# A change to a kernel

A Trainium2 kernel in raw Bass. Each change is traced through the code before it is run; then its result is given, and at the end why.

## The inputs

From the reference program:

~~~python
kernel_name = 'mk_gnn_preln_d4_gnn_r8_1b7988'
~~~

The reference program's inputs, by name, type and shape:

~~~text
x: float32 [6250, 128]
src: int32 [106250]
dst: int32 [106250]
edge_attr_128: float32 [106250, 128]
L0_gnn_W: float32 [128, 128]
L0_gnn_a: float32 [256]
L1_gnn_W1_w: float32 [128, 128]
L1_gnn_W1_b: float32 [128]
L1_gnn_W2_w: float32 [128, 128]
L1_gnn_W2_b: float32 [128]
L1_gnn_Watt_w: float32 [128, 128]
L1_gnn_Watt_b: float32 [128]
L1_gnn_a: float32 [256, 1]
L2_gnn_W_pre: float32 [128, 128]
L2_gnn_b_pre: float32 [128]
L2_gnn_W_conv: float32 [3, 128, 128]
L2_gnn_b_conv: float32 [3, 128]
L2_gnn_W_upd: float32 [3, 256, 128]
L2_gnn_b_upd: float32 [3, 128]
L3_gnn_W_f: float32 [384, 128]
L3_gnn_b_f: float32 [128]
L3_gnn_W_s: float32 [384, 128]
L3_gnn_b_s: float32 [128]
~~~

## The kernel

This version passes the check below. Parts that the changes do not touch are left out, as marked.

~~~python
from contextlib import ExitStack
import concourse.bass as bass
from concourse import mybir
F32 = mybir.dt.float32
BF16 = mybir.dt.bfloat16
I32 = mybir.dt.int32
ALU = mybir.AluOpType
ACT = mybir.ActivationFunctionType
AX = mybir.AxisListType
RMAX = bass.bass_isa.ReduceOp.max
P = 128
N = 6250
E = 106250
D = 128
BLKS = -(-N // P)
TAIL = N - (BLKS - 1) * P
NB = BLKS + 3
# ... lines 18 to 21 left out
PADKEY = BLKS * P
U = 4
RING = 4
ARING = 10
TILES = 880
BATCHES = TILES // U
PITCH = TILES + 1
ROWS = -(-E // P)
CHUNKS = -(-TILES // P)
# ... lines 31 to 37 stand in the diff
SR = 4
# ... lines 39 to 44 stand in the diff
    def peeled(s):
        if load is None:
            step(s, s % ring)
        else:
            step(s, s % ring, load.words(s, 1)[0] if load.lag <= s < count + load.lag else None)
    head = head or -(-max(lag, 1) // ring)
    for s in range(head * ring):
        peeled(s)
    if count > head * ring:
        with eng.Fori(head, count // ring) as i:
            words = load.words(i * ring, ring) if load else None
            for r in range(ring):
                step(i * ring + r, r, *([words[r]] if load else []))
    for s in range(count, count + lag):
        peeled(s)
class BlockWords:
    def __init__(self, nc, eng, table, lag):
        self.nc, self.eng, self.table, self.lag = nc, eng, table, lag
    def words(self, s, n):
        return self.nc.values_load_multi_w_load_instructions(
            self.table[0:1, bass.ds(s - self.lag, n)], engines=[self.eng.engine], min_val=0, max_val=0x3F3F3F3F,
            skip_runtime_bounds_check_because="a word holds four numbers below 64")[1]
    def blocks(self, word):
        return [self.nc.s_assert_within(
            self.eng.snap((word >> (8 * k)) & 63), 0, BLKS - 1,
            skip_runtime_bounds_check_because="a tile's block is counted over BLKS - 1 blocks") for k in range(U)]
def past(s, lag):
    return not isinstance(s, int) or s >= lag
def within(s, count):
    return not isinstance(s, int) or s < count
def hold_wait(eng, passed):
    eng.sem_inc(passed, 1)
def gnn(nc, io, out):
    with ExitStack() as ctx:
        def sb(name, shape, dt=F32):
            return ctx.enter_context(nc.sbuf_tensor(name, shape, dt))
# ... lines 81 to 83 left out
        def sem(name):
            in_use.append(nc.alloc_semaphore(name=name))
            return in_use[-1]
        def release():
            nc.clear_and_free_semaphores(list(in_use))
            in_use.clear()
            nc.all_engine_barrier()
        slab_x = sb("slab_x", [P, SLAB])
        slab_h = sb("slab_h", [P, SLAB])
# ... lines 93 to 107 stand in the diff
        ones = sb("ones", [P, P])
        stats = sb("stats", [P, 4, NB])
        by_src = {"idx": sb("src_idx", [P, TILES], I32), "lo": sb("src_lo", [P, TILES]),
                  "words": sb("src_words", [1, BATCHES], I32), "same": sb("src_same", [P, TILES])}
# ... lines 112 to 117 stand in the diff
        sorted_dst = dram("sorted_dst", [P, PITCH * REC])
        pairs = dram("pairs", [ROWS + 1, 2 * P], I32)
        tab0 = dram("tab0", [NB * P, W_ATT])
        tab1 = dram("tab1", [NB * P, W_ATT])
        tab2 = [dram(f"tab2_{n}", [NB * P, D]) for n in range(3)]
        tab3 = dram("tab3", [NB * P, 2 * D])
        weights, biases = {}, {}
        for name, width in (("l0", W_ATT), ("l1", W_ATT), ("l1w2", D), ("pre", D), ("td", 2 * D), ("ts", 2 * D),
                            ("edge", 2 * D)) + tuple((f"{k}{n}", D) for n in range(3) for k in ("agg", "own")):
# ... lines 127 to 130 left out
        def constants():
            made = sem("c_made")
            with nc.Block() as block:
                @block.gpsimd
                def _(pool):
                    pool.memset(ident[:], 0.0).then_inc(made, 1)
# ... lines 137 to 141 left out
                    pool.iota(part[:], pattern=[[0, 1]], base=0, channel_multiplier=1,
                              allow_small_or_imprecise_dtypes=True)
                    pool.wait_ge(made, 4)
                    pool.affine_select(out=ident[:], in_=ident[:], compare_op=ALU.not_equal, fill=1.0, base=0,
                                       pattern=[[-1, P]], channel_multiplier=1).then_inc(made, 1)
                    pool.affine_select(out=tri[:], in_=tri[:], compare_op=ALU.is_gt, fill=0.0, base=0,
                                       pattern=[[1, P]], channel_multiplier=-1).then_inc(made, 1)
                @block.vector
# ... lines 150 to 158 stand in the diff
            return {"record": home[:, 0:COLS * REC].rearrange("p (c w) -> p c w", w=REC),
                    "slot": home[:, COLS * REC:COLS * (REC + 1)].bitcast(I32),
                    "key": col(0).bitcast(I32), "nbr": col(1).bitcast(I32), "blk": col(2), "mask": col(3),
                    "scan": col(4), "pos": col(5), "int": col(6).bitcast(I32), "int2": col(7).bitcast(I32),
                    "mask2": col(6), "scan2": col(7)}
        cnt = sb("cnt", [P, 64])
        base = sb("base", [P, 64])
        start = sb("start", [P, 4])
        start_i = sb("start_i", [P, 2], I32)
        bucket = sb("bucket", [P, 8])
        part = sb("part", [P, 1])
# ... lines 170 to 173 left out
        def place_edges(tag, key_in, nbr_in, home, table, order, with_loops, scatter_of=None):
            v = sort_views(home)
            loaded, ready, chain = sem(f"{tag}_loaded"), sem(f"{tag}_ready"), sem(f"{tag}_chain")
            counted, placed, summed = sem(f"{tag}_counted"), sem(f"{tag}_placed"), sem(f"{tag}_summed")
            picked = sem(f"{tag}_picked")
            cleared, masked, passed = sem(f"{tag}_cleared"), sem(f"{tag}_masked"), sem(f"{tag}_passed")
            listed, numbered = sem(f"{tag}_listed"), sem(f"{tag}_numbered")
# ... lines 181 to 185 left out
            with ExitStack() as local, nc.Block() as block:
# ... lines 187 to 191 left out
                def _(sp):
# ... lines 193 to 221 left out
                    sp.dma_start(table[:, 0:TILES * REC], fill).then_inc(cleared, 16)
                    sp.wait_ge(cleared, 16)
                @block.vector
                def _(dve):
                    count = [0]
                    def link(ins):
                        count[0] += 1
                        ins.then_inc(chain, 1)
                        dve.wait_ge(chain, count[0])
# ... lines 231 to 249 left out
                        link(dve.tensor_tensor(v["mask"], v["key"], v["nbr"], ALU.is_equal))
                        link(dve.scalar_tensor_tensor(rec[:, :, 2], v["mask"], -1000.0, rec[:, :, 1],
                                                      ALU.mult, ALU.add))
# ... lines 253 to 263 left out
                    def count_step(s, r):
                        if past(s, 2):
                            dve.wait_ge(masked, s - 1)
                        dve.tensor_scalar(v[("mask", "pos")[r]], v["blk"], lane[:, bass.ds(s, 1)], 0.0,
                                          ALU.is_equal, ALU.add, accum_out=cnt[:, bass.ds(s, 1)]).then_inc(masked, 1)
# ... lines 269 to 294 left out
                    dve.tensor_tensor(start[0:BUCKETS, 0:1], number(4), number(1), ALU.mult).then_inc(counted, 1)
# ... lines 296 to 313 left out
                                      start[0:BUCKETS, 1:2], None, ALU.is_ge)
                    dve.tensor_scalar(v["mask"][0:BUCKETS, 0:TILES - COLS], tile_no[0:BUCKETS, COLS:TILES],
                                      start[0:BUCKETS, 1:2], None, ALU.is_ge).then_inc(counted, 1)
                    dve.wait_ge(summed, 5 if with_loops else 4)
                    link(dve.tensor_copy(base[:, 0:BUCKETS], bas[:, 0:BUCKETS]))
                    tb = rows2[:, 0:TILES]
                    dve.tensor_copy(tb[:, 0:512], til[:, 0, :])
                    link(dve.tensor_copy(tb[:, 512:TILES], til[:, 1, 0:TILES - 512]))
# ... lines 322 to 331 stand in the diff
                    for k in range(1, U):
                        link(dve.tensor_single_scalar(quad[:, :, k], quad[:, :, k], 8 * k, ALU.logical_shift_left))
                        link(dve.tensor_tensor(order["words"][:, :], order["words"][:, :], quad[:, :, k],
                                               ALU.bitwise_or))
                    def place_pair(i):
                        done = i * 6 + BUCKETS
                        pair = [(i * 2 + u, v[("mask", "mask2")[u]], v[("scan", "scan2")[u]]) for u in range(2)]
                        for u, (b, mask, scan) in enumerate(pair):
# ... lines 340 to 343 left out
                        for u, (b, mask, scan) in enumerate(pair):
                            dve.wait_ge(masked, done + 1 + u)
                            dve.tensor_tensor_scan(scan, mask, mask, base[:, bass.ds(b, 1)],
                                                   ALU.add, ALU.max).then_inc(masked, 1)
                        for u, (b, mask, scan) in enumerate(pair):
                            dve.wait_ge(masked, done + 3 + 2 * u)
                            hold_wait(dve, passed)
                            dve.copy_predicated(v["pos"], mask.bitcast(I32), scan).then_inc(masked, 1)
# ... lines 352 to 360 left out
                def _(pe):
# ... lines 362 to 381 left out
                    pe.wait_ge(counted, 5 if with_loops else 4)
# ... lines 383 to 393 left out
                def _(pool):
# ... lines 395 to 398 left out
                    if with_loops:
                        pool.wait_ge(chain, 3)
# ... lines 401 to 413 left out
        def scatter(pool, tag, home, table, first=0, count=COLS // SU):
            v = sort_views(home)
            staged, passed = sem(f"{tag}_staged"), sem(f"{tag}_passed")
# ... lines 417 to 419 left out
            def step(s, r):
                if within(s, count):
                    if past(s, SR):
                        pool.wait_ge(sent[r], ((s - r) // SR) * (16 * SU) if isinstance(s, int)
                                     else (s - r) * (16 * SU // SR))
                    pool.tensor_copy(scatter_rec[:, r, :],
                                     record[:, bass.ds(s * (SU * REC) + first * SU * REC, SU * REC)])
                    pool.tensor_copy(scatter_slot[:, r, :], v["slot"][:, bass.ds(s * SU + first * SU, SU)]
                                     ).then_inc(staged, 1)
                if past(s, 1):
                    before = (r - 1) % SR
                    pool.wait_ge(staged, s)
                    hold_wait(pool, passed)
                    for k in range(SU):
                        pool.indirect_dma_start(
                            out=target,
                            out_offset=bass.IndirectOffsetOnAxis(ap=scatter_slot[:, before, k:k + 1], axis=0),
                            in_=scatter_rec[:, before, k * REC:(k + 1) * REC], in_offset=None
                        ).then_inc(sent[before], 16)
# ... lines 439 to 448 left out
        def load_source_order():
# ... lines 450 to 457 left out
            with ExitStack() as local, nc.Block() as block:
                ends = [local.enter_context(nc.psum_tensor(f"ls_end{i}", [P, 1024], F32)) for i in range(2)]
# ... lines 460 to 521 left out
        def load_weights(pool_program=None):
# ... lines 523 to 530 left out
            with ExitStack() as local, nc.Block() as block:
                beside(block, pool_program)
                ps = [local.enter_context(nc.psum_tensor(f"w_ps{i}", [P, 512], F32)) for i in range(5)]
# ... lines 534 to 592 left out
                    def link(ins):
                        count[0] += 1
                        ins.then_inc(chain, 1)
                        dve.wait_ge(chain, count[0])
# ... lines 597 to 614 left out
        def dense(tag, sources, mats, bias, width, target=None, target2=None, table=None, relu=False,
# ... lines 616 to 626 left out
            with ExitStack() as local, nc.Block() as block:
# ... lines 628 to 631 left out
                def _(act):
                    def step(s, r):
                        if within(s, DBATCHES):
                            if past(s, 2):
                                act.wait_ge(turned, s - 1)
                            for i, src in enumerate(sources):
                                last = act.activation(stage[r][:, i, :, :], src[:, bass.ds(s * DB, DB), :], ACT.Copy)
                            last.then_inc(staged, 1)
                        if past(s, 1):
                            q = s - 1
                            act.wait_ge(turned, q + 1)
                            if past(s, 3):
                                act.wait_ge(produced, q - 1)
                            act.activation(tsb[1 - r], tp[1 - r][:, 0:ns * DB, :], ACT.Copy).then_inc(copied, 1)
                    steps(act, DBATCHES, 2, 1, step)
                @block.tensor
                def _(pe):
                    def step(s, r):
                        if within(s, DBATCHES):
                            pe.wait_ge(staged, s + 1)
                            if past(s, 2):
                                pe.wait_ge(copied, s - 1)
                            for i in range(ns):
                                for u in range(DB):
                                    last = pe.transpose(tp[r][:, i * DB + u, :], stage[r][:, i, u, :], ident[:])
                            last.then_inc(turned, 1)
                        if past(s, 1):
                            q = s - 1
                            pe.wait_ge(copied, q + 1)
                            if past(s, 3):
                                pe.wait_ge(evacuated, q - 1)
                            for u in range(DB):
                                for i in range(ns):
                                    last = pe.matmul(op[1 - r][:, u, 0:width], tsb[1 - r][:, i * DB + u, :],
                                                     mats[i][:, :], start=(i == 0), stop=(i == ns - 1))
                            last.then_inc(produced, 1)
                    steps(pe, DBATCHES, 2, 1, step)
                @block.vector
                def _(dve):
                    def step(q, r):
# ... lines 672 to 677 left out
                        for dst, at, w in halves:
                            if bias is None:
                                last = dve.tensor_copy(dst, op[r][:, :, at:at + w])
                            else:
                                last = dve.tensor_tensor(dst, op[r][:, :, at:at + w],
                                                         bias[:, at:at + w].unsqueeze(1).to_broadcast([P, DB, w]),
                                                         ALU.add)
                        if relu:
                            last.then_inc(added, 1)
                            dve.wait_ge(added, q + 1)
                            last = dve.tensor_scalar(halves[0][0], halves[0][0], 0.0, None, ALU.max)
                        if own_column is not None:
                            last = dve.tensor_tensor(own[:, bass.ds(q * DB, DB)], op[r][:, :, own_column],
                                                     bias[:, own_column:own_column + 1].to_broadcast([P, DB]),
                                                     ALU.add)
                        last.then_inc(evacuated, 1)
                    steps(dve, DBATCHES, 2, 0, step)
                if table is not None:
                    trows = table.rearrange("(b p) f -> p b f", p=P)
                    @block.sync
                    def _(sp):
                        def step(q, r):
                            sp.wait_ge(evacuated, q + 1)
                            src = oring[r] if target is None else target[:, bass.ds(q * DB, DB), :]
                            sp.dma_start(trows[:, bass.ds(q * DB, DB), :], src).then_inc(stored[r], 16)
# ... lines 703 to 705 left out
        def gathers(pool, tag, sources, freed, ring=RING):
            staged, passed = sem(f"{tag}_staged"), sem(f"{tag}_passed")
            def step(s, r):
                if within(s, BATCHES):
                    if past(s, ring):
                        for table, idx, stage, place, got in sources:
                            pool.wait_ge(got[r], (s // ring if isinstance(s, int) else (s - r) // ring) * (16 * U))
                    for table, idx, stage, place, got in sources:
                        last = pool.tensor_copy(stage[:, r, :], idx[:, bass.ds(s * U, U)])
                    last.then_inc(staged, 1)
                if past(s, 1):
                    q, before = s - 1, (r - 1) % ring
                    if past(s, ring + 1):
                        pool.wait_ge(freed, q - (ring - 1))
                    pool.wait_ge(staged, q + 1)
                    hold_wait(pool, passed)
                    for k in range(U):
                        for table, idx, stage, place, got in sources:
                            pool.indirect_dma_start(
                                out=place[:, before, k, :], out_offset=None, in_=table,
                                in_offset=bass.IndirectOffsetOnAxis(ap=stage[:, before, k:k + 1], axis=0)
                            ).then_inc(got[before], 16)
            steps(pool, BATCHES, ring, 1, step, head=2)
        def arrived(eng, got, s, r, per):
# ... lines 730 to 773 stand in the diff
                        block_of = load.blocks(word) if past(s, 4) else None
                        if within(s, BATCHES):
                            lo = order["lo"][:, bass.ds(s * U, U)].unsqueeze(2).to_broadcast([P, U, P])
# ... lines 777 to 855 stand in the diff
                            pe.wait_ge(copied, q + 1)
                            if past(s, 5):
                                pe.wait_ge(merged, (q - 1) * U)
                            for k in range(U):
# ... lines 860 to 875 stand in the diff
                            if past(s, 3):
                                act.wait_ge(turned, q - 1)
# ... lines 878 to 894 stand in the diff
            ring = rows[:, 0:RING * U * D].rearrange("p (r k f) -> p r k f", r=RING, k=U)
            hot = [rows2[:, r * U * P:(r + 1) * U * P].rearrange("p (k e) -> p k e", k=U) for r in range(2)]
            with ExitStack() as local, nc.Block() as block:
                op = [local.enter_context(nc.psum_tensor(f"{tag}_o{r}", [P, U, D], F32)) for r in range(2)]
                got = [sem(f"{tag}_got{r}") for r in range(RING)]
                @block.gpsimd
                def _(pool):
                    gathers(pool, tag, [(table, by_dst["idx"], stage_idx, ring, got)], mixed)
                @block.vector
                def _(dve):
                    dve.memset(sums, 0.0).then_inc(cleared, 1)
                    dve.wait_ge(cleared, 1)
                    load = BlockWords(nc, dve, by_dst["words"], 2)
                    def step(s, r, word):
                        r = r % 2
                        if past(s, 2):
                            dve.wait_ge(mixed, s - 1)
                        block_of = load.blocks(word) if past(s, 2) else None
                        for k in range(U):
                            if within(s, BATCHES):
                                last = dve.tensor_scalar(hot[r][:, k, :], lane[:],
                                                         by_dst["noloop"][:, bass.ds(s * U + k, 1)], None,
                                                         ALU.is_equal)
                                if k == U - 1:
                                    last.then_inc(hot_ready, 1)
                            if past(s, 2):
                                q = s - 2
                                acc = sums[:, bass.ds(block_of[k], 1), :].rearrange("p b f -> p (b f)")
                                dve.wait_ge(merged, q * U + k)
                                dve.tensor_tensor(acc, acc, op[r][:, k, :], ALU.add).then_inc(merged, 1)
                    steps(dve, BATCHES, RING, 2, step, load)
                @block.tensor
                def _(pe):
                    def step(s, r4):
                        r = r4 % 2
                        pe.wait_ge(hot_ready, s + 1)
                        arrived(pe, got, s, r4, 16 * U)
                        if past(s, 2):
                            pe.wait_ge(merged, (s - 1) * U)
                        for k in range(U):
                            last = pe.matmul(op[r][:, k, :], hot[r][:, k, :], ring[:, r4, k, :], start=True, stop=True)
                        last.then_inc(mixed, 1)
                    steps(pe, BATCHES, RING, 0, step)
        def gated(tag, table, edge_rows, own_gate, own_core, sums):
            hot_ready, turned, copied, joined = (sem(f"{tag}_{n}") for n in ("hot", "turned", "copied", "joined"))
            projected = sem(f"{tag}_projected")
            logged, split, gate_ready, sent = (sem(f"{tag}_{n}") for n in ("logged", "split", "gate", "sent"))
            mixed, merged, cleared, chain = (sem(f"{tag}_{n}") for n in ("mixed", "merged", "cleared", "chain"))
            ring = rows[:, :].rearrange("p (r k f) -> p r k f", r=RING, k=U)
# ... lines 944 to 947 left out
            def work(n):
                pos[0] += n
                assert pos[0] <= SLAB
                return home[:, pos[0] - n:pos[0]]
            tiles4 = lambda a: a.rearrange("p (k e) -> p k e", k=U)
# ... lines 953 to 961 left out
            with ExitStack() as local, nc.Block() as block:
                tp = [local.enter_context(nc.psum_tensor(f"{tag}_t{r}", [P, U, P], F32)) for r in range(2)]
# ... lines 964 to 976 left out
                def _(sp):
                    def step(s, r):
                        if past(s, RING):
                            sp.wait_ge(joined, s - (RING - 1))
                        first = nc.values_load_multi_w_load_instructions(
                            by_dst["edge"][0:1, bass.ds(s * U, U)], engines=[sp.engine], min_val=0, max_val=E - P,
                            skip_runtime_bounds_check_because="the first edges are clamped to E - P")[1]
                        for k in range(U):
                            sp.dma_start(ering[:, r, k, :], edge_rows[bass.ds(first[k], P), :]
                                         ).then_inc(edge_got[r], 16)
# ... lines 987 to 999 left out
                        def merge(*tiles):
                            for k in tiles if past(s, 5) else ():
                                acc = sums[:, bass.ds(block_of[k], 1), :].rearrange("p b f -> p (b f)")
                                dve.wait_ge(merged, (s - 5) * U + k)
                                dve.tensor_tensor(acc, acc, op[1 - r][:, k, :], ALU.add).then_inc(merged, 1)
# ... lines 1005 to 1031 left out
                def _(pe):
                    load = BlockWords(nc, pe, by_dst["words"], 1)
                    def step(s, r4, word):
# ... lines 1035 to 1060 left out
                        if past(s, 3):
# ... lines 1062 to 1065 left out
                            for k in range(U):
                                last = pe.matmul(op[c][:, k, :], hot[(r4 - 3) % RING][:, k, :], core[c][:, k, :],
# ... lines 1068 to 1071 left out
                def _(act):
                    act.preload_act_table_set("natural_log_exp_and_others")
                    def step(s, r4):
# ... lines 1075 to 1089 left out
                        if past(s, 2) and within(s, BATCHES + 2):
                            q = s - 2
                            act.wait_ge(joined, q + 1)
                            if past(s, 4):
                                act.wait_ge(mixed, q - 1)
                            act.activation(soft[r], both[r], ACT.Abs).then_inc(chain, 1)
                            act.wait_ge(chain, q * 2 + 1)
                            act.activation(soft[r], soft[r], ACT.Exp, scale=-1.0).then_inc(chain, 1)
                            act.wait_ge(chain, q * 2 + 2)
                            act.activation(soft[r], soft[r], ACT.Ln, bias=1.0).then_inc(logged, 1)
                    steps(act, BATCHES, RING, 3, step)
        def by_node(tag, program, pool_program=None, act_program=None):
            chain = sem(f"{tag}_chain")
            with nc.Block() as block:
                @block.vector
                def _(dve):
                    count = [0]
                    def link(ins):
                        count[0] += 1
                        ins.then_inc(chain, 1)
                        dve.wait_ge(chain, count[0])
# ... lines 1111 to 1118 left out
        own = sb("own", [P, NB])
        maxima = sb("maxima", [P, BLKS])
        node = sb("node", [P, 4, BLKS])
# ... lines 1122 to 1147 left out
        topped, overall, scaled = sem("topped"), sem("overall"), sem("scaled")
        prod = blocks(slab_a)
        def finish1(dve, link):
            dve.tensor_reduce(node[:, 0, 0:1], maxima[:], AX.X, ALU.max).then_inc(topped, 1)
            dve.wait_ge(overall, 1)
            link(dve.tensor_scalar(node[:, 1, :], maxima[:], node[:, 0, 1:2], None, ALU.subtract))
            dve.wait_ge(scaled, 1)
            link(dve.tensor_tensor(node[:, 3, :], weight, node[:, 2, :], ALU.mult))
            link(dve.tensor_scalar(node[:, 3, :], node[:, 3, :], 1e-9, None, ALU.add))
            link(dve.reciprocal(node[:, 3, :], node[:, 3, :]))
            link(dve.tensor_tensor(node[:, 3, :], node[:, 3, :], node[:, 2, :], ALU.mult))
            link(dve.tensor_tensor(message, message, spread_out(node[:, 3, :]), ALU.mult))
            link(dve.memset(prod, 0.0))
            link(dve.tensor_tensor(live(prod), live(h_v), message, ALU.mult))
        def overall_max(pool):
            pool.wait_ge(topped, 1)
            pool.partition_all_reduce(node[:, 0, 1:2], node[:, 0, 0:1], P, RMAX).then_inc(overall, 1)
# ... lines 1165 to 1171 stand in the diff
            first = [True]
            def link1(ins):
                if first[0]:
                    first[0] = False
                    ins.then_inc(diff, 1)
                    return
                link(ins)
            finish1(dve, link1)
# ... lines 1180 to 1206 left out
        written, summed3 = sem("written"), sem("summed3")
        with nc.Block() as block:
            @block.vector
            def _(dve):
                dve.tensor_tensor(x_v, x_v, sums2, ALU.add).then_inc(summed3, 1)
# ... lines 1212 to 1247 left out
~~~

## The check

Each version is built for the chip and then run in the instruction-level simulator with its race detector on. The run must end, and the outputs must be finite and agree with the reference within bounds. A version can fail by a data race, a semaphore race, a deadlock, NaN or inf, wrong values, a read of memory that it has not written, or a refusal by the build. The simulator fills memory that was never written with NaN and refuses most reads of bytes that still belong to an earlier tile. The race detector takes semaphore waits and drains, with what follows from them, as order. Queue order serves between TensorE's matmuls and transposes, except in the row-tile case below; on another engine it does not order a compute instruction's write after an earlier compute instruction's read, whatever the distance. It also counts as data races, when nothing orders them, two engines on one PSUM bank and 32-partition quadrant, reads included; two matmuls from different row tiles of one tiling mode into one bank and quadrant; and two Pool instructions in which different Q7 cores both read or both write the same 16 partitions, the cores being counted from each operand's start partition. A wait on an engine's compute instruction covers its earlier compute instructions. Most reads of SBUF or PSUM bytes last written under another tensor's name are refused, padding included.

## Change 1, to the kernel above

~~~diff
--- before.py
+++ after.py
@@ -31,7 +31,7 @@
 ONCE = ROWS * P - E
 assert ROWS + BLKS - 1 <= TILES and ROWS + BLKS + PADS // P <= PITCH and BATCHES % RING == BATCHES % ARING == BUCKETS % 2 == 0
 REC = 4
-FAR = -1.0e30
+MASKED = -1.0e34
 FLOOR = -1.0e28
 SLOPE = 0.2
 SU = 8
@@ -39,6 +39,7 @@
 BESIDE = (COLS // SU - 20, 4, 8, 8)
 SLAB = NB * 131 + 36
 W_ATT = 131
+RINGS = RING * U * 3 * D
 DB = 2
 DBATCHES = NB // DB
 def steps(eng, count, ring, lag, step, load=None, head=None):
@@ -93,15 +94,14 @@
         slab_acc = sb("slab_acc", [P, SLAB])
         slab_a = sb("slab_a", [P, SLAB])
         slab_b = sb("slab_b", [P, SLAB])
-        rings = sb("rings", [P, RING * U * 3 * D])
+        rings = sb("rings", [P, RINGS])
         rows, rows2 = rings[:, 0:RING * U * 2 * D], rings[:, RING * U * 2 * D:]
         def blocks(slab, width=D, n=NB):
             return slab[:, 0:n * width].rearrange("p (b f) -> p b f", f=width)
         x_v, h_v = blocks(slab_x), blocks(slab_h)
         ident = sb("ident", [P, P])
-        quarter = sb("quarter", [P, P])
         ident_bf = sb("ident_bf", [P, P], BF16)
-        far_bf = sb("far_bf", [P, P], BF16)
+        masked_bf = sb("masked_bf", [P, P], BF16)
         tri = sb("tri", [P, P])
         lane = sb("lane", [P, P])
         lane_bf = sb("lane_bf", [P, P], BF16)
@@ -112,6 +112,9 @@
         by_dst = {"idx": sb("dst_idx", [P, TILES], I32), "lo": sb("dst_lo", [P, TILES]),
                   "words": sb("dst_words", [1, BATCHES], I32), "same": sb("dst_same", [P, TILES]),
                   "noloop": sb("dst_noloop", [P, TILES]), "edge": sb("dst_edge", [P, TILES], I32)}
+        by_src["block"], by_dst["block"] = (
+            rings[:, RINGS - (n + 1) * TILES // 2:RINGS - n * TILES // 2].bitcast(BF16) for n in range(2))
+        assert ARING * U * W_ATT <= RINGS - TILES
         stage_idx = sb("stage_idx", [P, ARING, U], I32)
         stage_edge = sb("stage_edge", [P, RING, U], I32)
         sorted_src = dram("sorted_src", [P, PITCH * REC])
@@ -150,9 +153,8 @@
                 def _(dve):
                     dve.memset(ones[:], 1.0)
                     dve.wait_ge(made, 5)
-                    dve.tensor_scalar(quarter[:], ident[:], 0.25, None, ALU.mult)
                     dve.tensor_copy(ident_bf[:], ident[:])
-                    dve.tensor_scalar(far_bf[:], ident[:], 0.25 * FAR, None, ALU.mult)
+                    dve.tensor_scalar(masked_bf[:], ident[:], MASKED, None, ALU.mult)
         def sort_views(home):
             work = slab_b
             col = lambda n: work[:, n * COLS:(n + 1) * COLS]
@@ -322,10 +324,10 @@
                     dve.memset(order["same"][:, 0:1], 0.0)
                     link(dve.tensor_tensor(order["same"][:, 1:TILES], tb[:, 1:TILES], tb[:, 0:TILES - 1],
                                            ALU.is_equal))
-                    if with_loops:
-                        link(dve.tensor_scalar(order["same"][:, :], order["same"][:, :], 1.0, -FAR,
-                                               ALU.subtract, ALU.mult))
-                    tbi = rows2[0:1, TILES:2 * TILES].bitcast(I32)
+                    link(dve.tensor_scalar(order["same"][:, :], order["same"][:, :], 1.0, -FLOOR,
+                                           ALU.subtract, ALU.mult))
+                    dve.tensor_copy(order["block"], tb)
+                    tbi = slab_h[0:1, 3400:3400 + TILES].bitcast(I32)
                     link(dve.tensor_copy(tbi, tb[0:1, :]))
                     quad = tbi.rearrange("p (b k) -> p b k", k=U)
                     link(dve.tensor_copy(order["words"][:, :], quad[:, :, 0]))
@@ -730,44 +732,57 @@
             ring = len(got)
             eng.wait_ge(got[r], (s // ring + 1) * per if isinstance(s, int) else (s - r) // ring * per + per)
         def attention(tag, table, order, own, sums, floor_at_zero, maxima=None):
-            mask_ready, scored, leaky = sem(f"{tag}_mask"), sem(f"{tag}_scored"), sem(f"{tag}_leaky")
-            positive, passed = sem(f"{tag}_positive"), sem(f"{tag}_dve_passed")
+            mask_ready, scored, topped = sem(f"{tag}_mask"), sem(f"{tag}_scored"), sem(f"{tag}_topped")
             shift, chain, probs = sem(f"{tag}_shift"), sem(f"{tag}_chain"), sem(f"{tag}_probs")
-            turned, copied, mixed = sem(f"{tag}_turned"), sem(f"{tag}_copied"), sem(f"{tag}_mixed")
-            merged, cleared = sem(f"{tag}_merged"), sem(f"{tag}_cleared")
+            larger, turned, copied = sem(f"{tag}_larger"), sem(f"{tag}_turned"), sem(f"{tag}_copied")
+            mixed, merged, cleared = sem(f"{tag}_mixed"), sem(f"{tag}_merged"), sem(f"{tag}_cleared")
+            dropped = sem(f"{tag}_dropped")
+            own_turned, own_laid, own_wide = (sem(f"{tag}_own_{n}") for n in ("turned", "laid", "wide"))
             ring = rings[:, 0:ARING * U * W_ATT].rearrange("p (r k f) -> p r k f", r=ARING, k=U)
             at = [0]
             def work(n):
                 at[0] += n
+                assert at[0] <= SLAB
                 return slab_b[:, at[0] - n:at[0]]
             tiles4 = lambda a: a.rearrange("p (k e) -> p k e", k=U)
+            one_hot = slab_b[0:NB, 0:TILES]
+            own_rows = slab_b[0:NB, 1024:1024 + P]
+            steep = [tiles4(work(U * P)) for _ in range(2)]
+            flat = [tiles4(work(U * P)) for _ in range(2)]
+            prob_t = [tiles4(work(U * P)) for _ in range(2)]
             mask = [tiles4(work(U * P // 2).bitcast(BF16)) for _ in range(2)]
-            score = [tiles4(work(U * P)) for _ in range(2)]
-            prob = [tiles4(work(U * P)) for _ in range(2)]
-            prob_t = [tiles4(work(U * P)) for _ in range(2)]
+            own_of, run, peak = work(TILES), work(TILES + 1), work(TILES + 1)
             top = [work(U) for _ in range(2)]
-            run = [work(U + 1) for _ in range(5)]
+            most = [work(U) for _ in range(2)]
+            by_steep = [work(U) for _ in range(2)]
+            by_flat = [work(U) for _ in range(2)]
             drop = [work(U) for _ in range(2)]
-            minus = [work(U) for _ in range(2)]
             decay = [work(U) for _ in range(5)]
-            op0 = ALU.mult if floor_at_zero else ALU.add
             lanes_bf = lane_bf[:].unsqueeze(1).to_broadcast([P, U, P])
             K = 4
             with ExitStack() as local, nc.Block() as block:
                 xp = [local.enter_context(nc.psum_tensor(f"{tag}_x{r}", [P, U, P], F32)) for r in range(2)]
-                tp = local.enter_context(nc.psum_tensor(f"{tag}_t", [P, U, P], F32))
+                tp = [local.enter_context(nc.psum_tensor(f"{tag}_t{r}", [P, U, P], F32)) for r in range(2)]
                 op = [local.enter_context(nc.psum_tensor(f"{tag}_o{r}", [P, U, 256], F32)) for r in range(2)]
                 got = [sem(f"{tag}_got{r}") for r in range(ARING)]
+                wide = [x.rearrange("p k e -> p (k e)") for x in xp]
                 @block.gpsimd
                 def _(pool):
                     gathers(pool, tag, [(table, order["idx"], stage_idx, ring, got)], mixed, ARING)
                 @block.vector
                 def _(dve):
+                    dve.tensor_scalar(one_hot, order["block"][0:NB, :], part[0:NB, :], None, ALU.is_equal)
+                    dve.wait_ge(own_turned, 1)
+                    dve.tensor_copy(own_rows, tp[0][0:NB, 0, :]).then_inc(own_laid, 1)
                     dve.memset(sums, 0.0)
                     if maxima is not None:
-                        dve.memset(maxima, FAR)
-                    dve.memset(run[4], 0.0).then_inc(cleared, 1)
-                    dve.wait_ge(cleared, 1)
+                        dve.memset(maxima, FLOOR)
+                    dve.memset(peak[:, 0:1], 0.0)
+                    dve.memset(run[:, 0:1], 0.0).then_inc(cleared, 1)
+                    dve.wait_ge(own_wide, 1)
+                    dve.tensor_copy(own_of[:, 0:512], wide[0])
+                    dve.tensor_copy(own_of[:, 512:TILES], wide[1][:, 0:TILES - 512]).then_inc(cleared, 1)
+                    dve.wait_ge(cleared, 2)
                     load = BlockWords(nc, dve, order["words"], 4)
                     def step(s, rr, word):
                         r = rr % 2
@@ -777,79 +792,84 @@
                             if past(s, 2):
                                 dve.wait_ge(scored, s - 1)
                             dve.tensor_tensor(mask[r], lanes_bf, lo, ALU.not_equal).then_inc(mask_ready, 1)
-                        if past(s, 4):
-                            dve.wait_ge(mixed, s - 3)
+                        if past(s, 2) and within(s, BATCHES + 2):
+                            dve.wait_ge(probs, s - 1)
+                            dve.tensor_tensor(steep[r], steep[r], flat[r], ALU.max).then_inc(larger, 1)
                         def merge(k):
                             if not past(s, 4):
                                 return
                             q = s - 4
                             acc = sums[:, bass.ds(block_of[k], 1), :].rearrange("p b f -> p (b f)")
-                            dve.wait_ge(merged, q * U + k)
                             if maxima is not None:
                                 dve.tensor_copy(maxima[:, bass.ds(block_of[k], 1)],
-                                                run[(rr - 4) % 5][:, k + 1:k + 2])
+                                                peak[:, bass.ds(q * U + k + 1, 1)])
+                            if k == 0:
+                                dve.wait_ge(mixed, q + 1)
+                            dve.wait_ge(merged, q * U + k)
                             dve.scalar_tensor_tensor(acc, acc, decay[(rr - 4) % 5][:, k:k + 1],
                                                      op[r][:, k, 0:D + 1], ALU.mult, ALU.add).then_inc(merged, 1)
                         if not (past(s, 1) and within(s, BATCHES + 1)):
                             for k in range(U):
                                 merge(k)
                             return
+                        q, c = s - 1, 1 - r
+                        batch = lambda a, first=0: a[:, bass.ds(q * U + first, U)]
+                        now, own_now = batch(peak, 1), batch(own_of)
+                        dve.wait_ge(scored, q + 1)
+                        dve.tensor_reduce(top[c], xp[c][:], AX.X, ALU.max).then_inc(topped, 1)
                         merge(0)
-                        q, c, now, before = s - 1, 1 - r, (rr - 1) % 5, (rr - 2) % 5
-                        same = order["same"][:, bass.ds(q * U, U)]
-                        def link(ins, n):
-                            ins.then_inc(chain, 1)
-                            return q * K + n
-                        dve.wait_ge(positive, q + 1)
-                        hold_wait(dve, passed)
-                        for k in range(U):
-                            last = dve.tensor_tensor_reduce(
-                                out=score[c][:, k, :], in0=xp[c][:, k, :], in1=score[c][:, k, :], scale=1.0,
-                                scalar=FLOOR, op0=ALU.add, op1=ALU.max, accum_out=top[c][:, k:k + 1])
-                        last.then_inc(leaky, 1)
-                        carried = link(dve.tensor_copy(run[now][:, 0:1], run[before][:, U:U + 1]), 1)
+                        dve.wait_ge(topped, q + 1)
+                        dve.tensor_tensor_scan(batch(run, 1), batch(order["same"]), top[c],
+                                               run[:, bass.ds(q * U, 1)], ALU.add, ALU.max).then_inc(chain, 1)
                         merge(1)
-                        dve.wait_ge(leaky, q + 1)
-                        dve.wait_ge(chain, carried)
-                        scanned = link(dve.tensor_tensor_scan(run[now][:, 1:U + 1], same, top[c], run[now][:, 0:1],
-                                                              op0, ALU.max), 2)
+                        dve.wait_ge(chain, q * K + 1)
+                        dve.tensor_tensor(most[c], batch(run, 1), own_now, ALU.add).then_inc(chain, 1)
                         merge(2)
-                        dve.wait_ge(chain, scanned)
+                        dve.wait_ge(chain, q * K + 2)
+                        if floor_at_zero:
+                            dve.tensor_scalar(now, most[c], 0.0, None, ALU.max).then_inc(chain, 1)
+                        else:
+                            dve.scalar_tensor_tensor(now, most[c], SLOPE, most[c], ALU.mult, ALU.max
+                                                     ).then_inc(chain, 1)
+                        merge(3)
+                        dve.wait_ge(chain, q * K + 3)
                         if past(s, 3):
                             dve.wait_ge(probs, q - 1)
-                        kept = link(dve.tensor_tensor(drop[c], run[now][:, 0:U], same, op0), 3)
-                        dve.tensor_scalar(minus[c], run[now][:, 1:U + 1], -(1.0 - SLOPE), None, ALU.mult
-                                          ).then_inc(shift, 1)
-                        merge(3)
-                        dve.wait_ge(chain, kept)
-                        link(dve.tensor_tensor(drop[c], drop[c], run[now][:, 1:U + 1], ALU.subtract), 4)
+                        dve.tensor_tensor(by_steep[c], own_now, now, ALU.subtract)
+                        dve.scalar_tensor_tensor(by_flat[c], own_now, SLOPE, now, ALU.mult, ALU.subtract
+                                                 ).then_inc(shift, 1)
+                        dve.tensor_tensor(drop[c], batch(peak), now, ALU.subtract).then_inc(dropped, 1)
+                        dve.wait_ge(dropped, q + 1)
+                        dve.tensor_scalar(drop[c], drop[c], 0.0, None, ALU.min).then_inc(chain, 1)
                     steps(dve, BATCHES, ARING, 4, step, load)
                 @block.tensor
                 def _(pe):
-                    load = BlockWords(nc, pe, order["words"], 0)
-                    def step(s, rr, word):
+                    pe.transpose(tp[0][0:NB, 0, :], own[:, 0:NB], ident[:]).then_inc(own_turned, 1)
+                    pe.wait_ge(own_laid, 1)
+                    pe.matmul(wide[0], own_rows, one_hot[:, 0:512], start=True, stop=True)
+                    pe.matmul(wide[1][:, 0:TILES - 512], own_rows, one_hot[:, 512:TILES], start=True, stop=True
+                              ).then_inc(own_wide, 1)
+                    pe.wait_ge(cleared, 2)
+                    def step(s, rr):
                         r = rr % 2
                         if within(s, BATCHES):
-                            block_of = load.blocks(word)
                             pe.wait_ge(mask_ready, s + 1)
                             arrived(pe, got, s, rr, 16 * U)
                             if past(s, 2):
-                                pe.wait_ge(leaky, s - 1)
+                                pe.wait_ge(probs, s - 1)
                             for k in range(U):
-                                pe.matmul(xp[r][:, k, :], mask[r][:, k, :], far_bf[:], start=True, stop=False)
-                                pe.matmul(xp[r][:, k, :], ring[:, rr, k, D + 1:D + 2].to_broadcast([P, P]),
-                                          quarter[:], start=False, stop=False)
-                                last = pe.matmul(xp[r][:, k, :], quarter[:],
-                                                 own[:, bass.ds(block_of[k], 1)].to_broadcast([P, P]),
-                                                 start=False, stop=True)
+                                pe.matmul(xp[r][:, k, :], mask[r][:, k, :], masked_bf[:], start=True, stop=False)
+                                last = pe.matmul(xp[r][:, k, :],
+                                                 ring[:, rr, k, D + 1:D + 2].to_broadcast([P, P]),
+                                                 ident[:], start=False, stop=True)
                             last.then_inc(scored, 1)
                         if past(s, 2) and within(s, BATCHES + 2):
                             q = s - 2
-                            pe.wait_ge(probs, q + 1)
-                            if past(s, 3):
-                                pe.wait_ge(copied, q)
+                            pe.wait_ge(larger, q + 1)
+                            if past(s, 4):
+                                pe.wait_ge(copied, q - 1)
                             for k in range(U):
-                                last = pe.transpose(tp[:, k, :], prob[r][:, k, :], ident[:])
+                                last = pe.transpose(tp[r][:, k, :], steep[r][:, k, :], ident[:])
                             last.then_inc(turned, 1)
                         if past(s, 3):
                             q, c = s - 3, 1 - r
@@ -860,16 +880,17 @@
                                 last = pe.matmul(op[c][:, k, 0:D + 1], prob_t[c][:, k, :],
                                                  ring[:, (rr - 3) % ARING, k, 0:D + 1], start=True, stop=True)
                             last.then_inc(mixed, 1)
-                    steps(pe, BATCHES, ARING, 3, step, load)
+                    steps(pe, BATCHES, ARING, 3, step)
                 @block.scalar
                 def _(act):
                     def step(s, rr):
                         r = rr % 2
-                        if within(s, BATCHES):
-                            act.wait_ge(scored, s + 1)
-                            if past(s, 2):
-                                act.wait_ge(probs, s - 1)
-                            act.activation(score[r], xp[r][:], ACT.Relu, scale=4.0).then_inc(positive, 1)
+                        if past(s, 2):
+                            q = s - 2
+                            act.wait_ge(turned, q + 1)
+                            if past(s, 4):
+                                act.wait_ge(mixed, q - 1)
+                            act.activation(prob_t[r], tp[r][:], ACT.Copy).then_inc(copied, 1)
                         if past(s, 1) and within(s, BATCHES + 1):
                             q, c = s - 1, 1 - r
                             act.wait_ge(shift, q + 1)
@@ -878,17 +899,12 @@
                             if past(s, 6):
                                 act.wait_ge(merged, (q - 4) * U)
                             for k in range(U):
-                                act.activation(prob[c][:, k, :], score[c][:, k, :], ACT.Exp,
-                                               bias=minus[c][:, k:k + 1], scale=1.0 - SLOPE)
+                                act.activation(steep[c][:, k, :], xp[c][:, k, :], ACT.Exp,
+                                               bias=by_steep[c][:, k:k + 1])
+                                act.activation(flat[c][:, k, :], xp[c][:, k, :], ACT.Exp,
+                                               bias=by_flat[c][:, k:k + 1], scale=SLOPE)
                             act.wait_ge(chain, (q + 1) * K)
-                            act.activation(decay[(rr - 1) % 5], drop[c], ACT.Exp, scale=1.0 - SLOPE
-                                           ).then_inc(probs, 1)
-                        if past(s, 2):
-                            q = s - 2
-                            act.wait_ge(turned, q + 1)
-                            if past(s, 4):
-                                act.wait_ge(mixed, q - 1)
-                            act.activation(prob_t[r], tp[:], ACT.Copy).then_inc(copied, 1)
+                            act.activation(decay[(rr - 1) % 5], drop[c], ACT.Exp).then_inc(probs, 1)
                     steps(act, BATCHES, ARING, 2, step)
         def spread(tag, table, sums):
             hot_ready, mixed, merged, cleared = (sem(f"{tag}_{n}") for n in ("hot", "mixed", "merged", "cleared"))
@@ -1165,7 +1181,7 @@
         def exp_scale(act):
             act.wait_ge(overall, 1)
             act.wait_ge(chain_of_f1[0], 1)
-            act.activation(node[:, 2, :], node[:, 1, :], ACT.Exp, scale=1.0 - SLOPE).then_inc(scaled, 1)
+            act.activation(node[:, 2, :], node[:, 1, :], ACT.Exp).then_inc(scaled, 1)
         chain_of_f1 = [None]
         diff = sem("diff")
         def finish1_wrapped(dve, link):
~~~

### Trace

1. Hunks in order.
   - FAR is replaced by MASKED = -1e34, and RINGS = 4·4·3·128 = 6144 is named.
   - `quarter` goes, and `masked_bf` replaces `far_bf`.
   - `order["block"]` becomes two bf16 views at the tail of `rings`.
   - `place_edges`: `same` is now always turned into 0 or -1e28, `block` is copied from `tb`, and `tbi` moves to `slab_h[0:1, 3400:4280]`.
   - `attention`: new work buffers in `slab_b`, a second `tp`, and a prologue that spreads `own` over the tiles. The DVE, PE and ACT programs are rewritten. Semaphores `topped`, `larger`, `dropped` and `own_*` are new, while `leaky`, `positive` and `passed` go. In `merge`, the `maxima` copy now stands ahead of the `merged` wait.
   - `exp_scale` loses its scale.

2. Space. BLKS = 49, NB = 52, SLAB = 6848. The work sums are steep 1024, flat 2048, prob_t 3072, mask 3584, own_of 4464, run 5345, peak 6226, the five small pairs 6266, decay 6286. That is below 6848. PSUM holds xp 2 banks, tp 2, and op 2 × 1024 fp32 = 4 banks, so 8 in all for this block. Whether a PSUM tensor outlives the blocks is in omitted lines; none printed does.

3. The rings tail. `by_src["block"]` takes words 5704:6144 and `by_dst["block"]` 5264:5704. The gather ring ends at 10·4·131 = 5240, and `spread` reaches 4096 + 1024 = 5120. In `place_edges`, `tb` is words 4096:4976, so the copy does not overlap its source. The old `tbi` (4976:5856) would have, hence the move. Block numbers below 64 are exact in bf16. The next `link` is on the `tbi` copy, whose wait covers the block copy. Who else holds `slab_h` 3400:4280 is decided in omitted lines.

4. Prologue. DVE writes `one_hot` and waits `own_turned` 1. It copies `tp[0]` into `own_rows` with `own_laid`, which covers `one_hot` too. PE waits for that, then makes [128,512] and [128,368] with K = 52. DVE waits `own_wide`, copies both and raises `cleared` to 2; PE waits `cleared` 2 before the first xp matmul of its steps. `one_hot` lies under `steep` and `own_rows` under `flat[0]`. ACT writes those only after `shift` 1, which follows `own_wide` on DVE. Ordered.

5. Is the arithmetic right? xp is the neighbour term v, or about -1e34 where masked. `run` is max(run + same, top) and `most` is run + own. `now` is leaky(most), or max(most, 0). The probability is max(exp(v + own - now), exp(0.2(v + own) - now)), the leaky exponential, with both exponents at most 0. For a lane without edges so far, now ≈ -2e27; the masked flat exponent is -2e33 + 2e27, giving 0. For a new block, `drop` is clamped at 0 and acc is still zero. `maxima` now holds true scores, so exp without 0.8 agrees. Values hold, and no inf appears.

6. Handshakes at a middle step s = 10. PE refills xp[0] after `probs` 9, the last reader of batch 8. DVE takes the maximum for batch 8 after `probs` 9, then raises `larger` to 9. PE transposes after that and after `copied` 7, which frees tp[0] of batch 6. ACT rewrites steep[1] for batch 9 after `turned` 8, covering batch 7. DVE rewrites `by_steep[1]` after `probs` 8, covering batch 7. The op pair is kept by `merged` (q - 1)·U. `chain` gets four increments per batch: scan, most, now, drop. ACT waits (q + 1)·4.

7. Can these waits form a cycle? ACT step 10 waits `turned` 9, which needs PE step 10 and `larger` 9 from DVE step 10. DVE needs `probs` 9 from ACT step 9. Its `mixed` 7 comes from PE step 9. Each points to an earlier point, and the last steps only drain. No cycle.

8. Same-engine writes in `merge`, with `maxima` given. The new order is `dve.tensor_copy(maxima[:, bass.ds(block_of[k], 1)], ...)`, then at k = 0 the `mixed` wait, then `dve.wait_ge(merged, q * U + k)`, then the accumulate that increments `merged`. Adjacent tiles mostly share a block (about 18 tiles per block), so copies k and k + 1 write the same 128 words. What lies between them?

9. Step 10, q' = 6. Before merge(0) the reduce increments `topped`. Copy 0 is issued, then `merged` ≥ 24 is awaited, which covers only the previous batch's accumulates. Accumulate 0 is issued. Then comes `topped` ≥ 10, satisfied by the reduce issued before copy 0. The scan is issued, then copy 1. No wait between copy 0 and copy 1 is on copy 0 or on anything after it. `merged` ≥ 25 would be such a wait, but it now stands after copy 1.

10. Copies 1 and 2: the wait between is `chain` ≥ 37, met by the scan, which was issued before copy 1. `merged` ≥ 25 likewise precedes accumulate 1. Copies 2 and 3: `chain` ≥ 38 is the `most` instruction, issued before copy 2. Again nothing covers the earlier copy. In the tail steps, s ≥ 221, the four merges run back to back and copy k + 1 follows accumulate k without a wait. At s = 4 the same happens in the first merges.

11. Does queue order close it? The check takes waits and drains as order and gives queue order only to TensorE. The Trainium skill's page on VectorE says the per-op DRAIN is a start-to-start gap and no data-visibility fence. It does not speak of a write after a write. The printed `count_step` alternates `("mask", "pos")[r]` as throwaway outputs and waits `masked` s - 1, just what a rewrite on one engine needs. Formerly the `maxima` copy stood after the `merged` wait, which covered the previous copy. That cover is gone.

12. Does every attention call meet this? Only one given `maxima`; `finish1` reads `maxima`, so one call must fill it. The call lines are omitted.

13. Weighing. The rewritten pipeline, the prologue, the space and the arithmetic hold in the printed lines. The moved copy leaves two VectorE writes to one `maxima` column with no wait between them, on every schedule from the first merges on. The forecast is a data race, with some doubt about whether write-after-write on one in-order queue is counted.

Verdict before the run: it fails with a data race (chance of passing: 33 in 100).

### Result

The version failed with a data race.

~~~text
RaceCondition: Single-core race (core 0)
WRITE(maxima) without proper synchronization with prior op WRITE(maxima) which is DVE instruction #3796, but this WRITE is only synchronized with DVE instructions through #3795.
Prior Instruction I-6650 : DVE TensorCopy out=[dt.float32@maxima_set:R[DVE_tmp_6655][[49, 128], [1, 1]]] in=[dt.float32@slab_b_set+5346:[[6848, 128], [1, 1]]] 
Current Instruction I-6668 : DVE TensorCopy out=[dt.float32@maxima_set:R[DVE_tmp_6675][[49, 128], [1, 1]]] in=[dt.float32@slab_b_set+5347:[[6848, 128], [1, 1]]] 
~~~

## Trying a fix

Steps 8 to 10 found it. `peak` starts at `slab_b` word 5345, so 5346 (I-6650, #3796) and 5347 (I-6668) are tiles 0 and 1, copied at s = 4. The repair puts the `merged` wait before the copy again; `mixed` stays after.

~~~diff
--- before.py
+++ after.py
@@ -801,4 +801,5 @@
                             q = s - 4
                             acc = sums[:, bass.ds(block_of[k], 1), :].rearrange("p b f -> p (b f)")
+                            dve.wait_ge(merged, q * U + k)
                             if maxima is not None:
                                 dve.tensor_copy(maxima[:, bass.ds(block_of[k], 1)],
@@ -806,5 +807,4 @@
                             if k == 0:
                                 dve.wait_ge(mixed, q + 1)
-                            dve.wait_ge(merged, q * U + k)
                             dve.scalar_tensor_tensor(acc, acc, decay[(rr - 4) % 5][:, k:k + 1],
                                                      op[r][:, k, 0:D + 1], ALU.mult, ALU.add).then_inc(merged, 1)
~~~

Accumulate k - 1 follows copy k - 1 on VectorE, so `merged` at q * U + k covers both before copy k; for k = 0 it covers the previous batch. The wait counts only earlier VectorE increments, so no cycle or changed count arises. The values stay the same. The remaining risk is a second fault in the rewritten pipeline or in omitted holders of `slab_h` and the `rings` tail. Chance of passing: 85 in 100.

The patched version passed the check.

The run confirms that the earlier `merged` wait orders the `maxima` copies under the check; nothing was run on a chip. The patch cures the fault. Copy 0 of a batch still goes ahead of the `mixed` wait, as the change set out to do. Copy k above 0 can no longer be issued before accumulate k - 1 is done, so that overlap is given up. The printed lines show no other place to mend.

## Why change 1 failed

The deciding rule is the check's: waits and drains are order, and queue order serves only TensorE. The run applies it to write after write. Before the change the `merged` wait stood ahead of the copy and protected it. The Trainium skill's VectorE page calls the DRAIN a start-to-start gap and no visibility fence, and the case it reports measuring is read after write. Harm on a chip is unclear and not run.

The trace in hindsight. The forecast was right, and by the real cause. Steps 8, 9 and 11 decided it: 9 names the stale `topped` wait, 11 the cover formerly given by the `merged` wait.

One side figure is too narrow. Step 5 says that for a lane without edges so far "`now` ≈ -2e27". That holds without `floor_at_zero`, and only in the first block or in a block that follows one where the lane had edges. `run` gains -1e28 at each further block start while the lane stays empty, so `now` falls by about 2e27 per block, still finite. Step 10 is also loose on s = 4: the merges there are interleaved with the scan and its waits and do not run back to back as in the tail; the race is there all the same.

The result settles step 13's doubt: write after write on the in-order VectorE queue is counted. The pass of the patched version closes the doubts about handshakes and values as far as the check goes. Steps 2, 3 and 12 leaned on left-out lines for PSUM lifetimes, `slab_h` and the call that gives `maxima`; the message confirms such a call.

To carry over. When a write to a location that successive trips rewrite, on an engine other than TensorE, is moved across a semaphore wait, list the waits and drains left between two consecutive such writes. Check that one of them can pass only once the earlier write, or a later compute instruction of the same engine, is done, be it directly or through another engine's wait.
